# A change to a kernel

A Trainium2 kernel in raw Bass. Each change is traced through the code before it is run; then its result is given, and at the end why.

## The inputs

From the reference program:

~~~python
kernel_name = 'mk_flamingo_gated_d2_seqx_r4_0a4cf0'
~~~

The reference program's inputs, by name, type and shape:

~~~text
x: float32 [2, 1024, 256]
ctx_1024: float32 [2, 77, 256]
mask_BxS2_bf0: bool [2, 77]
g_xattn: float32 [2]
g_ffn: float32 [2]
L0_xattn_Wq: float32 [256, 256]
L0_xattn_bq: float32 [256]
L0_xattn_Wk: float32 [256, 256]
L0_xattn_bk: float32 [256]
L0_xattn_Wv: float32 [256, 256]
L0_xattn_bv: float32 [256]
L0_ffn_w_gate: float32 [768, 256]
L0_ffn_w_up: float32 [768, 256]
L0_ffn_w_down: float32 [256, 768]
L1_xattn_Wq: float32 [256, 256]
L1_xattn_bq: float32 [256]
L1_xattn_Wk: float32 [256, 256]
L1_xattn_bk: float32 [256]
L1_xattn_Wv: float32 [256, 256]
L1_xattn_bv: float32 [256]
L1_xattn_Wo: float32 [256, 256]
L1_xattn_bo: float32 [256]
L1_xattn_logit_scale: float32 [16]
L1_xattn_bias_table: float32 [257, 16]
L1_ffn_w_red: float32 [256, 16]
L1_ffn_wg: float32 [8, 16]
L1_ffn_W1: float32 [8, 256, 512]
L1_ffn_b1: float32 [8, 512]
L1_ffn_W2: float32 [8, 512, 256]
L1_ffn_b2: float32 [8, 256]
~~~

## The kernel

This version passes the check below. Parts that the changes do not touch are left out, as marked.

~~~python
import numpy as np
import concourse.bass as bass
from concourse import mybir
from contextlib import ExitStack
F32 = mybir.dt.float32
BF16 = mybir.dt.bfloat16
I16 = mybir.dt.int16
I32 = mybir.dt.int32
U8 = mybir.dt.uint8
ALU = mybir.AluOpType
ACT = mybir.ActivationFunctionType
AX = mybir.AxisListType
ds = bass.ds
P = 128
NB, S, D = 2, 1024, 256
NT = NB * S // P
TB = S // P
KEYS = 77
CH = D // P
H, HD = 16, 16
HK = H * KEYS
HQ = 4
HQK = HQ * KEYS
NQ = H // HQ
VE = 2 * HD
F = 768
FJ = F // P
BLK = 32
QB = 512
NQB = NB * S // QB
HB = QB // 2
E, HID, G = 8, 512, 16
# ... lines 33 to 38 left out
ROW = D + 2
# ... lines 40 to 50 left out
MX, MG, MZ, MU, MP = 1, 2, 3, 4, 5
CSC, K1, V1S, WRT_, WGT_, GMS = 1, 2, 3, 4, 5, 6
class Signals:
    def __init__(self, sem):
# ... lines 55 to 58 left out
        self.ld_l1 = sem("ld_l1")
# ... lines 60 to 68 left out
        self.pool_consts = sem("pool_consts")
# ... lines 70 to 73 left out
        self.k0_ps = sem("k0_ps")
        self.k0_sb = sem("k0_sb")
        self.a0_ps = sem("a0_ps")
        self.a0_sb = sem("a0_sb")
        self.v0_ps = sem("v0_ps")
        self.v0_sb = sem("v0_sb")
# ... lines 80 to 86 stand in the diff
        self.ext_sb = sem("ext_sb")
        self.wrT_sb = sem("wrT_sb")
        self.wss_sb = sem("wss_sb")
        self.wnorm_sb = sem("wnorm_sb")
        self.wgn_sb = sem("wgn_sb")
        self.wgT_sb = sem("wgT_sb")
        self.gm_sb = sem("gm_sb")
# ... lines 94 to 96 left out
        self.wsteps_sb = sem("wsteps_sb")
        self.wround_sb = sem("wround_sb")
        self.wq_sb = sem("wq_sb")
        self.wT_ps = sem("wT_ps")
        self.wT_sb = sem("wT_sb")
        self.mv_a = sem("mv_a")
# ... lines 103 to 109 stand in the diff
        self.xT_sb = sem("xT_sb")
        self.s0_ps = sem("s0_ps")
        self.nmax_a = sem("nmax_a")
        self.p0 = sem("p0")
        self.pT0_ps = sem("pT0_ps")
        self.pT0_sb = sem("pT0_sb")
        self.o0_ps = sem("o0_ps")
        self.x1_done = sem("x1_done")
        self.mv_b = sem("mv_b")
        self.rstd_b = sem("rstd_b")
        self.y_b = sem("y_b")
        self.y2T_ps = sem("y2T_ps")
# ... lines 122 to 128 stand in the diff
        self.gu_sb = sem("gu_sb")
        self.scal_g = sem("scal_g")
        self.sig_done = sem("sig_done")
        self.z_done = sem("z_done")
# ... lines 133 to 139 stand in the diff
        self.x2_done = sem("x2_done")
        self.mv_c = sem("mv_c")
        self.rstd_c = sem("rstd_c")
        self.y_c = sem("y_c")
        self.y3T_ps = sem("y3T_ps")
        self.y3T_sb = sem("y3T_sb")
# ... lines 146 to 199 left out
        self.act_step = sem("act_step")
# ... lines 201 to 205 left out
        self.eng, self.sem, self.base, self.n = eng, sem, 0, 0
# ... lines 207 to 210 left out
    def link(self, ins):
        self.eng.wait_ge(self.sem, self.mark(ins))
    def enter(self, i, per):
        self.done, self.per = self.base + self.n, per
# ... lines 215 to 218 left out
def flamingo_kernel(nc, a, out):
    ctx = ExitStack()
    with ctx:
        def sb(name, shape, dt=F32):
            return ctx.enter_context(nc.sbuf_tensor(name, shape, dt))
        def sem(name):
            return ctx.enter_context(nc.semaphore(name))
        bank = [ctx.enter_context(nc.psum_tensor(f"bank{i}", [P, 512], F32)) for i in range(8)]
        pb = [b[:, :] for b in bank]
        rows_d = nc.dram_tensor("token_rows", [NT * P, ROW], F32).ap()
        ext_d = nc.dram_tensor("bias_by_distance", [H, EXT], F32).ap()
        X = sb("x_rows", [P, NT, ROW])
        YT = sb("yT", [P, CH, NB * S])
        BIGG = sb("big_g", [P, FJ * NB * S])
        BIGU = sb("big_u", [P, FJ * NB * S])
        TMP = sb("tmp", [P, 6144])
        FW = sb("ffn_w", [P, 4608])
        GT = BIGG[:, :].rearrange("p (j n) -> p j n", j=FJ)
        UT_ = BIGU[:, :].rearrange("p (j n) -> p j n", j=FJ)
# ... lines 238 to 248 left out
        ident = sb("ident", [P, P])
        flipb = sb("flipb", [P, P], BF16)
        ones = sb("ones", [P, P])
        onesb = sb("onesb", [P, P], BF16)
        before = sb("before", [P, P], BF16)
        headof = sb("headof", [P, 8])
        expand = part(BIGU, 10880, [H, D])
        mhalf = sb("mhalf", [P, NT])
        half = sb("half", [E, 1])
        warm = sb("warm", [1, 1])
# ... lines 259 to 300 left out
        WUT = part(FW, 0, [P, CH, F])
        WGT = part(FW, CH * F, [P, CH, F])
        WDT = part(FW, 2 * CH * F, [P, FJ, D])
        WNI = part(BIGU, 0, [P, 48, BLK])
        wamax = sb("wamax", [P, 144])
        wscale = sb("wscale", [P, 144])
        wrec = sb("wrec", [P, 144])
        amY = sb("amY", [P, NT // 4])
        amG = sb("amG", [P, NQB * FJ])
        amU = sb("amU", [P, NQB * FJ])
# ... lines 311 to 316 stand in the diff
        nz = part(TMP, 0, [P, 2, HF], I16)
        nu = part(TMP, HF, [P, 2, HF], I16)
        y3 = part(TMP, 0, [P, 4, D])
        WK1 = part(BIGU, 9280, [P, CH, D])
        WV1 = part(BIGU, 9792, [P, CH, D])
# ... lines 322 to 324 left out
        bk1 = sb("bk1", [P, CH])
        bv1 = part(BIGU, 10304, [1, D])
        bo1 = sb("bo1", [P, D])
        ls = sb("ls", [H, 1])
        els = sb("els", [H, 1])
        hscale = sb("hscale", [H, 1])
        cscale = sb("cscale", [P, CH])
        keep8 = sb("keep8", [P, NB * KEYS], U8)
        keep = part(BIGU, 10560, [P, NB * KEYS])
        K1T = sb("k1T", [P, CH, NB * KEYS])
        KBD = sb("k_blockdiag", [P, NB * CH * 8, KEYS])
        V1 = sb("v1", [KEYS, NB * H, VE])
# ... lines 337 to 354 left out
        WR = part(BIGU, 11136, [P, CH, G])
        WRT = part(BIGU, 11168, [G, D])
        wg = sb("wg", [E, G])
        wg2 = sb("wg2", [E, G])
        wgn = sb("wgn", [E, G])
        wss = sb("wss", [E, 3])
        WGNT = sb("wgnT", [G, E])
        GM = sb("gm", [P, CH, 32])
        W1 = part(BIGG, 0, [P, E * CH, HID])
        W2 = part(BIGU, 0, [P, E * HJ, D])
        B1 = part(FW, 0, [P, E * HID])
# ... lines 366 to 417 left out
        def _(sp):
# ... lines 419 to 431 left out
            for n, g in enumerate(("g_xattn", "g_ffn")):
                sp.dma_start(gates[:, 2 * n:2 * n + 2], row(a[g]).to_broadcast([P, 2])).then_inc(s.ld_l0, 16)
# ... lines 434 to 441 left out
            sp.dma_start(WK1, chunks(a["L1_xattn_Wk"])).then_inc(s.ld_l1, 16)
            sp.dma_start(WV1, chunks(a["L1_xattn_Wv"])).then_inc(s.ld_l1, 16)
            sp.dma_start(WQ1[:, :, :], chunks(a["L1_xattn_Wq"])).then_inc(s.ld_l1, 16)
            sp.dma_start(WO1[:, :, :], chunks(a["L1_xattn_Wo"])).then_inc(s.ld_l1, 16)
            sp.dma_start(bq1[:, :], column(a["L1_xattn_bq"]), allow_slow_non_contiguous=True).then_inc(s.ld_l1, 16)
            sp.dma_start(bk1[:, :], column(a["L1_xattn_bk"]), allow_slow_non_contiguous=True).then_inc(s.ld_l1, 16)
            sp.dma_start(bv1, row(a["L1_xattn_bv"])).then_inc(s.ld_l1, 16)
            sp.dma_start(bo1[:, :], row(a["L1_xattn_bo"]).to_broadcast([P, D])).then_inc(s.ld_l1, 16)
            sp.dma_start(ls[:, :], a["L1_xattn_logit_scale"].rearrange("(h a) -> h a", a=1)).then_inc(s.ld_l1, 16)
            mask = a["mask_BxS2_bf0"].rearrange("b k -> (b k)").rearrange("(a n) -> a n", a=1)
            sp.dma_start(keep8[:, :], mask.to_broadcast([P, NB * KEYS])).then_inc(s.ld_l1, 16)
            sp.dma_start(mrow8[:, :], mask).then_inc(s.ld_l1, 16)
            sp.dma_start(WR, chunks(a["L1_ffn_w_red"])).then_inc(s.ld_l1, 16)
            sp.dma_start(wg[:, :], a["L1_ffn_wg"]).then_inc(s.ld_l1, 16)
            sp.dma_start(tab0[:, :], a["L1_xattn_bias_table"][0:1, :]).then_inc(s.ld_l1, 16)
# ... lines 457 to 465 left out
            sp.wait_ge(s.p_done, 2 + 2 * NQB)
# ... lines 467 to 477 left out
            sp.dma_start(B1, row(a["L1_ffn_b1"].rearrange("e h -> (e h)")).to_broadcast([P, E * HID])).then_inc(s.ld_b1, 16)
            sp.wait_ge(s.x3_done, NT)
            sp.dma_start(B2, row(a["L1_ffn_b2"].rearrange("e h -> (e h)")).to_broadcast([P, E * D])).then_inc(s.ld_b2, 16)
            rows_t = rows_d.rearrange("(t p) c -> p t c", p=P)
            sp.wait_ge(s.ln_row, 1)
            sp.dma_start(rows_t[:, 0:TB, :], X[:, 0:TB, :]).then_inc(s.row_stored0, 16)
            sp.dma_start(rows_t[:, TB + NEAR:NT, :], X[:, TB + NEAR:NT, :]).then_inc(s.row_stored1, 16)
            sp.wait_ge(s.ln_row, 2)
            sp.dma_start(rows_t[:, TB:TB + NEAR, :], X[:, TB:TB + NEAR, :]).then_inc(s.row_stored2, 16)
        @block.gpsimd
        def _(pool):
            c = Chain(pool, s.pool_step)
            c.link(pool.memset(ident[:, :], 0.0))
            c.link(pool.memset(ones[:, :], 1.0))
            c.link(pool.affine_select(out=ident[:, :], in_=ident[:, :], compare_op=ALU.not_equal, fill=1.0,
                                      base=0, pattern=[[-1, P]], channel_multiplier=1))
            pool.tensor_copy(onesb[:, :], ones[:, :])
# ... lines 495 to 497 left out
            pool.memset(half[:, :], 0.5)
            pool.memset(warm[:, :], 0.0)
            pool.memset(GM[:, :, :], 0.0)
            pool.memset(mhalf[:, :], -0.5).then_inc(s.consts, 1)
            c.link(pool.affine_select(out=headof[:, :], in_=ones[:, 0:8], compare_op=ALU.is_ge, fill=0.0,
                                      base=0, pattern=[[-HD, 8]], channel_multiplier=1))
            c.link(pool.affine_select(out=headof[:, :], in_=headof[:, :], compare_op=ALU.is_ge, fill=0.0,
                                      base=HD - 1, pattern=[[HD, 8]], channel_multiplier=-1))
            c.link(pool.memset(expand, 1.0))
            c.link(pool.affine_select(out=expand, in_=expand, compare_op=ALU.is_ge, fill=0.0,
                                      base=0, pattern=[[1, D]], channel_multiplier=-HD))
            c.link(pool.affine_select(out=expand, in_=expand, compare_op=ALU.is_ge, fill=0.0,
                                      base=HD - 1, pattern=[[-1, D]], channel_multiplier=HD))
            c.link(pool.affine_select(out=before[:, :], in_=onesb[:, :], compare_op=ALU.is_gt, fill=0.0,
                                      base=0, pattern=[[1, P]], channel_multiplier=-1))
            c.link(pool.affine_select(out=earlier[:, :, :], in_=ones[:, 0:E * E].rearrange("p (a b) -> p a b", a=E),
# ... lines 514 to 525 left out
            pool.tensor_copy(rank[:, :], rank_i).then_inc(s.pool_consts, 1)
            def rstds(t, mv_ready, done, per):
                pool.wait_ge(mv_ready, t + 4)
                pool.sem_inc(s.pool_past, 1)
                c.link(pool.tensor_scalar(ve[:, :], mv[:, :, 1], EPS, None, ALU.add))
                pool.tensor_tensor(rstd[:, :], ve[:, :], mhalf[:, 0:4], ALU.pow).then_inc(done, 1)
            def rstds_of(a, b, ready, done, n):
                pool.wait_ge(ready, n)
                c.link(pool.tensor_scalar(ve4[:, a:b], mv4[:, a:b, 1], EPS, None, ALU.add))
                pool.tensor_tensor(rstd4[:, a:b], ve4[:, a:b], mhalf[:, a:b], ALU.pow).then_inc(done, 1)
            def quantised(n, part_):
                b = slice(48 * n, 48 * (n + 1))
                if part_ == 0:
                    pool.wait_ge(s.wstep_sb, n + 1)
                    if n:
                        pool.wait_ge(s.wq_sb, n)
                    pool.tensor_tensor(WNI, WN[:, b, :], wrec[:, b].unsqueeze(2).to_broadcast([P, 48, BLK]),
                                       ALU.mult).then_inc(s.wsteps_sb, 1)
                else:
                    pool.wait_ge(s.wround_sb, n + 1)
                    (pool.tensor_tensor(WN[:, b, :], WNI, wscale[:, b].unsqueeze(2).to_broadcast([P, 48, BLK]),
                                              ALU.mult)).then_inc(s.wq_sb, 1)
# ... lines 548 to 550 left out
            rstds_a(1)
            for g in range(NT // 4):
                rstds(4 * g, s.mv_b, s.rstd_b, 2)
                if g < 2:
                    rstds_a(g + 2)
                if g == 0:
# ... lines 557 to 570 stand in the diff
            for b in range(NB):
                pool.tensor_copy(mask16[:, b, :].rearrange("p (h k) -> p h k", h=H),
                                 mrow3[:, b, :].unsqueeze(1).to_broadcast([1, H, KEYS]))
            pool.wait_ge(s.y2T_ps, 2 * NQB)
            for k in range(3):
                f3 = far3[:, k, :].rearrange("p (h k) -> p h k", h=H)
                ins = pool.tensor_copy(f3, tab0[:, :].unsqueeze(2).to_broadcast([1, H, KEYS]))
                if k < 2:
                    c.link(ins)
                    c.link(pool.tensor_tensor(tab0[:, :], tab0[:, :], f3[:, :, 0], ALU.subtract))
            ins.then_inc(s.const_sb, 1)
# ... lines 582 to 593 stand in the diff
                for ci in range(CH):
                    n = (b * CH + ci) * 8
                    last = pool.tensor_tensor(KBD[:, n:n + 8, :],
# ... lines 597 to 602 stand in the diff
            with pool.Fori(0, NT // 4) as i:
                c.enter(i, 1)
                rstds(4 * i, s.mv_c, s.rstd_c, 1)
            c.leave(NT // 4)
            pool.wait_ge(s.wo_sb, 1)
            pool.wait_ge(s.y_c, NT)
            pool.tensor_tensor(X[:, :, 0:D], X[:, :, 0:D], bo1[:, :].unsqueeze(1).to_broadcast([P, NT, D]),
                               ALU.add).then_inc(s.bo_added, 1)
# ... lines 611 to 650 left out
        def _(act):
            c = Chain(act, s.act_step)
            def copy(out_, in_, ready, n, done, **k):
                act.wait_ge(ready, n)
                act.activation(out_, in_, ACT.Copy, **k).then_inc(done, 1)
# ... lines 656 to 659 left out
            copy(CTXT, pb[0][:, 0:2 * NB * KEYS].rearrange("p (c n) -> p c n", c=CH), s.ctxT_ps, 1, s.ctxT_sb)
# ... lines 661 to 664 left out
            copy(A0[:, :, :], pb[3][:, 0:2 * NB * KEYS].rearrange("p (c n) -> p c n", c=CH), s.a0_ps, 1, s.a0_sb)
            copy(R0, pb[3][:, 320:320 + NB * KEYS], s.a0_ps, 1, s.a0_sb)
            copy(V0[:, :, :], pb[4][0:KEYS, :].rearrange("p (b n) -> p b n", b=NB), s.v0_ps, 1, s.v0_sb,
                 scale=tg[0:KEYS, 0:1])
            def xT_out(g):
                for ci in range(CH):
                    copy(xTa[:, ci, :], pb[ci], s.xT_ps, CH * g + ci + 1, s.xT_sb)
            def weights0(g):
                act.wait_ge(s.nmax_a, g + 1)
                for u in range(4):
                    act.activation(pa[:, u, :], s0[:, u, :], ACT.Exp, bias=nmax[:, u:u + 1],
                                   accum_out=den[:, g % 2, u:u + 1]).then_inc(s.p0, 1)
            def weights0T(g):
                copy(pTa.rearrange("k u p -> k (u p)"), pb[3][0:KEYS, :], s.pT0_ps, g + 1, s.pT0_sb)
            def y2T_out(g):
                for ci in range(CH):
                    copy(YT[:, ci, g * QB:(g + 1) * QB], pb[6 + ci], s.y2T_ps, CH * g + ci + 1, s.y2T_sb)
# ... lines 682 to 688 left out
            for g in range(NT // 4):
                weights0T(g)
                if g < NT // 4 - 1:
                    weights0(g + 1)
                if g < NT // 4 - 2:
                    xT_out(g + 2)
                if g == 1:
# ... lines 696 to 709 stand in the diff
            for q in range(NQB):
                if q == 1:
                    rounded(1)
                if q == 2:
# ... lines 714 to 729 stand in the diff
            with act.Fori(0, NQB) as q:
                c.enter(q, 2)
                for h in range(2):
                    act.wait_ge(s.z_done, 2 * q + h + 1)
                    n3 = ng[:, h, :].rearrange("p (j n) -> p j n", j=3)
                    c.link(act.activation(n3, GT[:, 3 * h:3 * h + 3, ds(q * QB, QB)], ACT.Copy,
                                          scale=sc[:, 13:14]))
                    act.activation(sig[:, h, :], ng[:, h, :], ACT.Sigmoid, scale=sc[:, 12:13]).then_inc(s.sig_done, 1)
                    for j in range(3 * h, 3 * h + 3):
                        copy(UT_[:, j, ds(q * QB, QB)], pb[j], s.gu_ps, FJ * (NQB + q) + j + 1, s.gu_sb)
            c.leave(NQB)
            act.wait_ge(s.scal_z, 1)
            with act.Fori(0, NQB) as q:
                for h in range(2):
                    act.wait_ge(s.p_done, 2 * q + h + 1)
                    act.activation(nz[:, h, :].rearrange("p (j n) -> p j n", j=3),
                                   GT[:, 3 * h:3 * h + 3, ds(q * QB, QB)], ACT.Copy, scale=sc[:, 15:16])
                    act.wait_ge(s.scal_u, 1)
                    act.activation(nu[:, h, :].rearrange("p (j n) -> p j n", j=3),
                                   UT_[:, 3 * h:3 * h + 3, ds(q * QB, QB)], ACT.Copy,
                                   scale=sc[:, 17:18]).then_inc(s.nzu_done, 1)
            def ints(q):
                copy(UT_[:, :, ds(q * HB, HB)], GT[:, :, ds(q * HB, HB)], s.tq_p, q + 1, s.no_done, bias=-MAGIC)
# ... lines 753 to 758 left out
            def y3_out(q):
                for u in range(4):
                    o = position(4 * q + u) * P
                    ps = pb[u if q == NQB - 1 else 4 + u]
                    copy(YT[:, :, o:o + P], ps[:, 0:D].rearrange("p (c n) -> p c n", c=CH),
                         s.y3T_ps, 4 + 4 * q + u + 1, s.y3T_sb)
            with act.Fori(0, 2 * NQB) as q:
                ints(q)
            for q in range(NQB):
                if q == NQB - 1:
                    queries(0)
                y3_out(q)
            def weightsT(t, m):
                copy(pT[:, m // NQ, (m % NQ) * 512:(m % NQ + 1) * 512], pb[6 + m % 2][0:KEYS, :],
                     s.pT_ps, NQ * t + m + 1, s.pT_sb)
            def heads_out(t, u):
                copy(oT[:, u, :], pb[u], s.oT_ps, t + u + 1, s.oT_sb)
            def attended(t, u):
                copy(attT[:, u, :], pb[5][:, 0:D], s.attT_ps, t + u + 1, s.attT_sb)
            def pair(t, first=False, last=False):
                for k in range(2 * NQ):
                    if k >= 2:
                        weightsT(t, k - 2)
                    elif not first:
                        weightsT(t - 2, k + 6)
# ... lines 784 to 791 left out
                    act.activation(e4, e4, ACT.Exp).then_inc(s.e_exp, 1)
# ... lines 793 to 799 left out
            for k in range(2):
                weightsT(NT - 2, k + 6)
# ... lines 802 to 815 left out
            act.activation(LX, LX, ACT.Exp).then_inc(s.ex_sb, 1)
# ... lines 817 to 850 left out
        def _(dve):
            c = Chain(dve, s.dve_step)
            def stats(tiles, ready, after=None):
                if after is not None:
                    dve.wait_ge(*after)
                    dve.sem_inc(s.dve_past, 1)
                marks = [c.mark(dve.bn_stats(stat[:, u, :], x)) for u, x in enumerate(tiles)]
                dve.wait_ge(s.dve_step, marks[3])
                dve.sem_inc(s.dve_past, 1)
# ... lines 860 to 863 left out
            def rows(t):
                return X[:, ds(t, 1), 0:D].rearrange("p a d -> p (a d)")
            def moments0(g):
# ... lines 867 to 870 left out
                for u in range(4):
                    c.mark(dve.bn_stats(stat0[:, u, :], X[:, 4 * g + u, 0:D]))
# ... lines 873 to 875 left out
            def scores0(g):
# ... lines 877 to 881 left out
                for u in range(4):
                    c.mark(dve.scalar_tensor_tensor(s0[:, u, :], pb[2][:, u * KEYS:(u + 1) * KEYS],
                                                    rstd4[:, 4 * g + u:4 * g + u + 1], R0[:, b * KEYS:(b + 1) * KEYS],
                                                    ALU.mult, ALU.add))
                dve.wait_ge(s.dve_step, c.base + c.n)
                dve.tensor_reduce(nmax[:, :], s0, AX.X, ALU.max, negate=True).then_inc(s.nmax_a, 1)
            def weight_steps(n):
                b = slice(48 * n, 48 * (n + 1))
                c.link(dve.tensor_reduce(wamax[:, b], WN[:, b, :], AX.X, ALU.max, apply_absolute_value=True))
                c.link(dve.tensor_scalar(wscale[:, b], wamax[:, b], 1.0 / 7.0, TINY, ALU.mult, ALU.max))
                dve.reciprocal(wrec[:, b], wscale[:, b]).then_inc(s.wstep_sb, 1)
            def y2_in(g):
# ... lines 894 to 896 left out
                for u in range(4):
                    normalise(u, y2a[:, u, :], X[:, 4 * g + u, 0:D]).then_inc(s.y_b, 1)
                dve.wait_ge(s.y_b, 4 * g + 4)
                c.mark(dve.tensor_reduce(amY[:, g:g + 1], y2a, AX.XY, ALU.max, apply_absolute_value=True))
            dve.wait_ge(s.wq0T_ps, 1)
            c.link(dve.tensor_reduce(wqm, pb[1].rearrange("p (c n) -> p c n", c=CH), AX.X, ALU.add))
# ... lines 903 to 905 left out
            for ci in range(CH):
                ins = dve.tensor_scalar(K0T[:, ci, :], pb[2][:, ci * NB * KEYS:(ci + 1) * NB * KEYS],
                                        bk0[:, ci:ci + 1], D ** -0.5, ALU.add, ALU.mult)
# ... lines 909 to 913 left out
            for g in range(NT // 4):
# ... lines 915 to 917 left out
                c.link(dve.reciprocal(rden[:, :], den[:, g % 2, :]))
                for u in range(4):
                    x = X[:, 4 * g + u, 0:D]
                    dve.wait_ge(s.o0_ps, 4 * g + (2 if u < 2 else 4))
                    dve.scalar_tensor_tensor(x, pb[4 + u // 2][:, u % 2 * D:(u % 2 + 1) * D], rden[:, u:u + 1], x,
                                             ALU.mult, ALU.add).then_inc(s.x1_done, 1)
# ... lines 924 to 933 stand in the diff
                if unit is None:
                    scalar(k, amax, ALU.mult, 1.0 / QMAX, ALU.max, TINY)
                    c.link(dve.reciprocal(sc[:, k + 1:k + 2], sc[:, k:k + 1]))
                else:
                    scalar(k, amax, ALU.mult, unit)
                    scalar(k, sc[:, k:k + 1], ALU.mult, 1.0 / QMAX, ALU.max, TINY)
# ... lines 940 to 947 stand in the diff
                dve.tensor_scalar(YT[:, :, q * QB:(q + 1) * QB], YT[:, :, q * QB:(q + 1) * QB], sc[:, 11:12], MAGIC,
# ... lines 949 to 960 stand in the diff
                c.enter(q, FJ)
                for j in range(FJ):
                    dve.wait_ge(s.gu_sb, FJ + FJ * q + j + 1)
                    c.mark(dve.tensor_reduce(amG[:, ds(FJ * q + j, 1)], GT[:, j, ds(q * QB, QB)], AX.X, ALU.max,
                                             apply_absolute_value=True))
# ... lines 966 to 988 stand in the diff
                dve.wait_ge(s.sig_done, 2 * q + h + 1)
                return c.mark(dve.tensor_scalar(sig[:, h, :], sig[:, h, :], (U16 - 1) / U16, MAGIC / U16,
                                                ALU.min, ALU.add))
            def gated(q, h, mark):
                dve.wait_ge(s.dve_step, mark)
                dve.scalar_tensor_tensor(GT[:, half(h), ds(q * QB, QB)], sig[:, h, :].rearrange("p (j n) -> p j n", j=3),
                                         MAGIC / U16, ng[:, h, :].rearrange("p (j n) -> p j n", j=3),
                                         ALU.subtract, ALU.mult).then_inc(s.z_done, 1)
            def largest_gated(q, h):
                dve.wait_ge(s.z_done, 2 + 2 * q + h + 1)
                c.mark(dve.tensor_reduce(amZ[:, ds(2 * q + h, 1)], GT[:, half(h), ds(q * QB, QB)], AX.XY, ALU.max,
                                         apply_absolute_value=True))
            def largest_up(q, h):
                for j in range(3 * h, 3 * h + 3):
                    dve.wait_ge(s.gu_sb, FJ + FJ * (NQB + q) + j + 1)
                    c.mark(dve.tensor_reduce(amU[:, ds(FJ * q + j, 1)], UT_[:, j, ds(q * QB, QB)], AX.X, ALU.max,
                                             apply_absolute_value=True))
            with dve.Fori(0, NQB) as q:
                c.enter(q, FJ + 4)
# ... lines 1008 to 1015 left out
            c.leave(NQB)
            dve.wait_ge(s.dve_step, c.base)
            dve.tensor_reduce(sc[:, 4:5], amZ[:, :], AX.X, ALU.max).then_inc(s.am_sb, 1)
            dve.tensor_reduce(sc[:, 6:7], amU[:, :], AX.X, ALU.max).then_inc(s.am_sb, 1)
            dve.wait_ge(s.ar_sb, MZ)
            dve.sem_inc(s.p_done, 2)
            step_of(14, sc[:, 5:6], sc[:, 12:13])
            dve.sem_inc(s.scal_z, 1)
            dve.wait_ge(s.ar_sb, MU)
            step_of(16, sc[:, 7:8], sc[:, 10:11])
            dve.sem_inc(s.scal_u, 1)
            scalar(18, sc[:, 14:15], ALU.mult, sc[:, 16:17])
            with dve.Fori(0, NQB) as q:
                c.enter(q, 2)
                for h in range(2):
                    dve.wait_ge(s.nzu_done, 2 * q + h + 1)
                    dve.tensor_tensor(GT[:, half(h), ds(q * QB, QB)], nz[:, h, :].rearrange("p (j n) -> p j n", j=3),
                                      nu[:, h, :].rearrange("p (j n) -> p j n", j=3), ALU.mult).then_inc(s.p_done, 1)
                for h in range(2):
                    dve.wait_ge(s.p_done, 2 + 2 * q + h + 1)
                    c.mark(dve.tensor_reduce(amP[:, ds(2 * q + h, 1)], GT[:, half(h), ds(q * QB, QB)], AX.XY, ALU.max,
                                             apply_absolute_value=True))
            c.leave(NQB)
            dve.wait_ge(s.dve_step, c.base)
            dve.tensor_reduce(sc[:, 8:9], amP[:, :], AX.X, ALU.max).then_inc(s.am_sb, 1)
            dve.wait_ge(s.ar_sb, MP)
            step_of(19, sc[:, 9:10], sc[:, 18:19])
            with dve.Fori(0, 2 * NQB) as q:
                b = GT[:, :, ds(q * HB, HB)]
                dve.tensor_scalar(b, b, sc[:, 20:21], MAGIC, ALU.mult, ALU.add).then_inc(s.tq_p, 1)
            scalar(21, sc[:, 19:20], ALU.mult, tg[:, 2:3])
            with dve.Fori(0, NT // 4) as i:
                c.enter(i, 4)
                t = 4 * i
                for u in range(4):
                    dve.wait_ge(s.dn_ps, t + u + 1)
                    dve.scalar_tensor_tensor(rows(t + u), pb[u][:, 0:D], sc[:, 21:22], rows(t + u),
                                             ALU.mult, ALU.add).then_inc(s.x2_done, 1)
# ... lines 1054 to 1059 left out
            def head_out(t, u):
                dve.wait_ge(s.o_ps, t + u + 1)
                o = pb[u][:, 0:H * VE].rearrange("p (h d) -> p h d", d=VE)
                c.link(dve.reciprocal(rd[:, u, :], o[:, :, HD]))
                dve.tensor_tensor(att[:, u, :].rearrange("p (h d) -> p h d", d=HD), o[:, :, 0:HD],
                                  rd[:, u, :].unsqueeze(2).to_broadcast([P, H, HD]), ALU.mult).then_inc(s.att_sb, 1)
            def residual(t, tile, u):
                dve.wait_ge(s.wo_ps, t + u + 1)
                dve.tensor_tensor(rows(tile + u), pb[5][:, 0:D], rows(tile + u), ALU.add).then_inc(s.x3_done, 1)
            def moments(t, tile):
                dve.wait_ge(s.x3_done, t + 2)
                dve.sem_inc(s.dve_past, 1)
# ... lines 1072 to 1074 left out
                dve.sem_inc(s.dve_past, 1)
# ... lines 1076 to 1079 left out
            def pair(t, before):
                for k in range(2 * NQ):
# ... lines 1082 to 1093 left out
                    dve.tensor_tensor(e_[:, u, hq * HQK:(hq + 1) * HQK].rearrange("p (h k) -> p h k", h=HQ), s4,
                                      m4.unsqueeze(2).to_broadcast([P, HQ, KEYS]), ALU.subtract).then_inc(s.e_sub, 1)
# ... lines 1096 to 1187 left out
            dve.scalar_tensor_tensor(sid, tok, -float(P), gone, ALU.add, ALU.add).then_inc(s.owner_sb, 1)
# ... lines 1189 to 1192 left out
            def bias1(u, i):
                e = dve.value_load(EXPS[0:1, ds(2 * i + u, 1)], min_val=0, max_val=E - 1)
                dve.wait_ge(s.h_ps, 2 * i + u + 1)
                dve.tensor_tensor(hb[:, u, :], pb[2 + u], B1[:, ds(e * HID, HID)], ALU.add).then_inc(s.hb_sb, 1)
# ... lines 1197 to 1199 left out
            def result(u, i, first=False):
# ... lines 1201 to 1206 left out
                dve.scalar_tensor_tensor(res[:, u, :], ob[:, u, :], coef_s[:, ds(2 * i + u, 1)], row[:, 0:D],
                                         ALU.mult, ALU.add).then_inc(s.res_sb, 1)
# ... lines 1209 to 1215 left out
            dve.sem_inc(s.res_sb, 2)
# ... lines 1217 to 1229 left out
        def _(pe):
            def mm(out_, lhsT, rhs, first, last):
                return pe.matmul(out_, lhsT=lhsT, rhs=rhs, start=first, stop=last)
# ... lines 1233 to 1244 left out
            def keysT(ps, w, done):
                for dj in range(CH):
                    for ci in range(CH):
                        ins = mm(ps[:, dj * NB * KEYS:(dj + 1) * NB * KEYS], w[:, ci, dj * P:(dj + 1) * P],
                                 CTXT[:, ci, :], ci == 0, ci == CH - 1)
                ins.then_inc(done, 1)
            def values(ps, w, bias, done):
                for b in range(NB):
                    for ci in range(CH):
                        mm(ps[0:KEYS, b * D:(b + 1) * D], CTXT[:, ci, b * KEYS:(b + 1) * KEYS], w[:, ci, :], ci == 0, False)
                    ins = mm(ps[0:KEYS, b * D:(b + 1) * D], ones[0:1, 0:KEYS], bias, False, True)
                ins.then_inc(done, 1)
            pe.wait_ge(s.ctxT_sb, 1)
            keysT(pb[2], WK0, s.k0_ps)
            values(pb[4], WV0, bv0, s.v0_ps)
            pe.wait_ge(s.wq0T_sb, CH)
            pe.wait_ge(s.k0_sb, 1)
            for ci in range(CH):
                for dj in range(CH):
                    mm(pb[3][:, ci * NB * KEYS:(ci + 1) * NB * KEYS], WQ0T[:, dj, ci * P:(ci + 1) * P], K0T[:, dj, :],
                       dj == 0, dj == CH - 1)
            for dj in range(CH):
                ins = mm(pb[3][:, 320:320 + NB * KEYS], bq0[:, dj:dj + 1].to_broadcast([P, P]), K0T[:, dj, :],
                         dj == 0, dj == CH - 1)
            ins.then_inc(s.a0_ps, 1)
            def transposed(ps, y, done):
                for ci in range(CH):
                    ins = pe.transpose(ps[:, ci * P:(ci + 1) * P], y[:, ci * P:(ci + 1) * P], ident[:, :])
                ins.then_inc(done, 1)
            def x_in(g):
                if g % 2 == 0:
                    pe.wait_ge((s.ld_x, s.ld_x1)[g // 2], 16)
                if g:
                    pe.wait_ge(s.xT_sb, CH * g)
                for ci in range(CH):
                    for u in range(4):
                        ins = pe.transpose(pb[ci][:, u * P:(u + 1) * P], X[:, 4 * g + u, ci * P:(ci + 1) * P], ident[:, :])
                    ins.then_inc(s.xT_ps, 1)
            def scores0(g):
                sl = slice(4 * g // TB * KEYS, (4 * g // TB + 1) * KEYS)
                pe.wait_ge(s.xT_sb, CH * (g + 1))
                if g:
                    pe.wait_ge(s.nmax_a, g)
                for u in range(4):
                    for ci in range(CH):
                        ins = mm(pb[2][:, u * KEYS:(u + 1) * KEYS], xTa[:, ci, u * P:(u + 1) * P], A0[:, ci, sl],
                                 ci == 0, ci == CH - 1)
                ins.then_inc(s.s0_ps, 1)
            def weights0T(g):
                for u in range(4):
                    pe.wait_ge(s.p0, 4 * g + u + 1)
                    ins = pe.transpose(pb[3][0:KEYS, u * P:(u + 1) * P], pa[:, u, :], ident[:, :])
                ins.then_inc(s.pT0_ps, 1)
            def attended0(g):
                pe.wait_ge(s.pT0_sb, g + 1)
                if g:
                    pe.wait_ge(s.x1_done, 4 * g)
                for u in range(4):
                    mm(pb[4 + u // 2][:, u % 2 * D:(u % 2 + 1) * D], pTa[:, u, :], V0[:, 4 * g // TB, :],
                       True, True).then_inc(s.o0_ps, 1)
            def y2_in(g):
# ... lines 1306 to 1308 left out
                for ci in range(CH):
                    for u in range(4):
                        ins = pe.transpose(pb[6 + ci][:, u * P:(u + 1) * P], y2a[:, u, ci * P:(ci + 1) * P], ident[:, :])
# ... lines 1312 to 1315 left out
            scores0(0)
            x_in(1)
            for g in range(NT // 4):
                weights0T(g)
                if g < NT // 4 - 1:
                    scores0(g + 1)
# ... lines 1322 to 1375 stand in the diff
                    for j in range(FJ):
                        pe.wait_ge(s.gu_sb, FJ * (n * NQB + q) + j + 1)
                        for ci in range(CH):
                            ins = mm(pb[j], w[:, ci, j * P:(j + 1) * P], YT[:, ci, ds(q * QB, QB)], ci == 0, ci == CH - 1)
                        ins.then_inc(s.gu_ps, 1)
            def down(q):
                for u in range(4):
# ... lines 1383 to 1386 left out
                    for j in range(FJ):
                        ins = mm(pb[u][:, 0:D], UT_[:, j, t * P:(t + 1) * P], WDT[:, j, :], j == 0, j == FJ - 1)
                    ins.then_inc(s.dn_ps, 1)
            def queries(t):
                for dj in range(CH):
                    for ci in range(CH):
                        ins = mm(pb[4][:, dj * 2 * P:(dj + 1) * 2 * P], WQ1[:, ci, dj * P:(dj + 1) * P],
                                 YT[:, ci, ds(t * P, 2 * P)], ci == 0, ci == CH - 1)
                ins.then_inc(s.q_ps, 2)
            def y3_in(q):
                for u in range(4):
# ... lines 1398 to 1400 left out
                    transposed(pb[u if q == NQB - 1 else 4 + u], y3[:, u, :], s.y3T_ps)
            pe.wait_ge(s.gu_sb, FJ + 2 * FJ * NQB)
            pe.sem_inc(s.y3T_ps, 4)
            for q in range(NQB):
# ... lines 1405 to 1407 left out
            pe.wait_ge(s.y3T_sb, 4 * NQB - 7)
            queries(0)
            y3_in(NQB - 1)
            def scores(b, k, near):
                u, hq = k // NQ, k % NQ
                ps = pb[2 + k % 2][:, 0:HQK]
                cols = slice(hq * HQK, (hq + 1) * HQK)
                ci, n = hq // 2, (b * CH + hq // 2) * 8 + (hq % 2) * HQ
                mm(ps, qT[:, ci, u * P:(u + 1) * P], KBD[:, n:n + HQ, :].rearrange("p h k -> p (h k)"), True, False)
                if near:
                    for m in range(3):
                        mm(ps, flipb[:, :], BN[:, 3 * u + m, cols], False, False)
                ins = mm(ps, onesb[0:1 if near else 4, :], CM[0:1 if near else 4, b, cols], False, True)
                ins.then_inc(s.s_ps, 1)
            def weightsT(t, k):
                u, hq = k // NQ, k % NQ
                pe.wait_ge(s.e_exp, NQ * t + k + 1)
                for h in range(HQ):
                    ins = pe.transpose(pb[6 + k % 2][0:KEYS, h * P:(h + 1) * P],
                                       e_[:, u, hq * HQK + h * KEYS:hq * HQK + (h + 1) * KEYS], ident[:, :])
                ins.then_inc(s.pT_ps, 1)
            def heads(b, t, k):
                u, hq = k // NQ, k % NQ
                pe.wait_ge(s.pT_sb, NQ * t + k + 1)
                for g in range(HQ):
                    h = hq * HQ + g
                    ins = mm(pb[u][g * VE:(g + 1) * VE, hq * P:(hq + 1) * P], V1[:, b * H + h, :],
# ... lines 1435 to 1437 left out
            def tokens_back(t, u):
                pe.wait_ge(s.oT_sb, t + u + 1)
                for hq in range(NQ):
                    ins = pe.transpose(pb[u][:, hq * P:(hq + 1) * P], oT[:, u, hq * P:(hq + 1) * P], ident[:, :])
# ... lines 1442 to 1445 left out
            def project(t, u):
                pe.wait_ge(s.attT_sb, t + u + 1)
                for ci in range(CH):
                    ins = mm(pb[5][:, 0:D], attT[:, u, ci * P:(ci + 1) * P], WO1[:, ci, :], ci == 0, ci == CH - 1)
# ... lines 1450 to 1506 left out
            def logits_back(g):
                pe.wait_ge(s.lT_sb, g + 1)
                pe.transpose(pb[6][:, g * P:(g + 1) * P], lT[:, g % 2, :], ident[:, :]).then_inc(s.lg_ps, 1)
# ... lines 1510 to 1595 left out
~~~

## The check

Each version is built for the chip and then run in the instruction-level simulator with its race detector on. The run must end, and the outputs must be finite and agree with the reference within bounds. A version can fail by a data race, a semaphore race, a deadlock, NaN or inf, wrong values, a read of memory that it has not written, or a refusal by the build. The simulator fills memory that was never written with NaN and refuses most reads of bytes that still belong to an earlier tile.

## Change 1, to the kernel above

~~~diff
--- before.py
+++ after.py
@@ -80,7 +80,6 @@
         self.els_sb = sem("els_sb")
         self.hsc_sb = sem("hsc_sb")
         self.l1_ps = sem("l1_ps")
-        self.csc_sb = sem("csc_sb")
         self.k1_sb = sem("k1_sb")
         self.v1_sb = sem("v1_sb")
         self.kbd_sb = sem("kbd_sb")
@@ -103,7 +102,8 @@
         self.rstd_a = sem("rstd_a")
         self.keep_sb = sem("keep_sb")
         self.slots_sb = sem("slots_sb")
-        self.wn_sb = sem("wn_sb")
+        self.wdT_ps = sem("wdT_ps")
+        self.wdT_sb = sem("wdT_sb")
         self.scal_u = sem("scal_u")
         self.wqm_sb = sem("wqm_sb")
         self.xT_ps = sem("xT_ps")
@@ -122,7 +122,6 @@
         self.y2T_sb = sem("y2T_sb")
         self.am_sb = sem("am_sb")
         self.ar_sb = sem("ar_sb")
-        self.scal_x = sem("scal_x")
         self.tq_y = sem("tq_y")
         self.nq = sem("nq")
         self.gu_ps = sem("gu_ps")
@@ -133,7 +132,6 @@
         self.scal_z = sem("scal_z")
         self.nzu_done = sem("nzu_done")
         self.p_done = sem("p_done")
-        self.scal_p = sem("scal_p")
         self.tq_p = sem("tq_p")
         self.no_done = sem("no_done")
         self.dn_ps = sem("dn_ps")
@@ -311,6 +309,7 @@
         amZ = sb("amZ", [P, 2 * NQB])
         amP = sb("amP", [P, 2 * NQB])
         sc = sb("scalars", [P, 32])
+        diag = sb("diag", [P, P])
         HF = 3 * QB
         ng = part(TMP, 0, [P, 2, HF], I16)
         sig = part(TMP, 2 * HF, [P, 2, HF])
@@ -557,14 +556,15 @@
                     quantised(0, 0)
                 if g == 1:
                     quantised(0, 1)
-            pool.wait_ge(s.ld_l1, 16 * 14)
-            pool.tensor_scalar(keep, keep8[:, :], -1.0, 1.0, ALU.mult, ALU.add).then_inc(s.keep_sb, 1)
+                    pool.wait_ge(s.ld_l1, 16 * 14)
+                    pool.tensor_scalar(keep, keep8[:, :], -1.0, 1.0, ALU.mult, ALU.add).then_inc(s.keep_sb, 1)
+                    pool.wait_ge(s.wss_sb, 1)
+                    pool.tensor_tensor(wss[:, 1:2], wss[:, 0:1], half[:, :], ALU.pow).then_inc(s.wnorm_sb, 1)
             def all_max(n):
                 pool.wait_ge(s.am_sb, n)
                 k = 2 * (n - 1)
                 pool.partition_all_reduce(sc[:, k + 1:k + 2], sc[:, k:k + 1], P,
                                           bass.bass_isa.ReduceOp.max).then_inc(s.ar_sb, 1)
-            all_max(MX)
             quantised(1, 0)
             c.link(pool.tensor_scalar(mrow, mrow8[:, :], NEG, None, ALU.mult))
             mrow3 = mrow.rearrange("p (b k) -> p b k", b=NB)
@@ -582,12 +582,9 @@
             pool.wait_ge(s.ld_ext, 16)
             c.link(pool.tensor_copy(ext[:, 0:MAXD - 1], tabT[:, 0:1].to_broadcast([H, MAXD - 1])))
             pool.tensor_copy(ext[:, MAXD - 1:EXT], tabT[:, 0:EXT - MAXD + 1]).then_inc(s.ext_sb, 1)
-            pool.wait_ge(s.wss_sb, 1)
-            pool.tensor_tensor(wss[:, 1:2], wss[:, 0:1], half[:, :], ALU.pow).then_inc(s.wnorm_sb, 1)
             quantised(1, 1)
             quantised(2, 0)
             quantised(2, 1)
-            all_max(MG)
             pool.wait_ge(s.k1_sb, 1)
             K1B = K1T[:, :, :].rearrange("p c (b k) -> p c b k", b=NB)
             for b in range(NB):
@@ -597,6 +594,7 @@
                                               K1B[:, ci, b, :].unsqueeze(1).to_broadcast([P, 8, KEYS]),
                                               headof[:, :].unsqueeze(2).to_broadcast([P, 8, KEYS]), ALU.mult)
             last.then_inc(s.kbd_sb, 1)
+            all_max(MG)
             all_max(MZ)
             all_max(MU)
             all_max(MP)
@@ -696,14 +694,20 @@
                     rounded(0)
                 if g:
                     y2T_out(g - 1)
-            act.wait_ge(s.ld_l1, 16 * 14)
-            act.activation(els[:, :], ls[:, :], ACT.Exp).then_inc(s.els_sb, 1)
+                if g == 0:
+                    act.wait_ge(s.ld_l1, 16 * 14)
+                    act.activation(els[:, :], ls[:, :], ACT.Exp).then_inc(s.els_sb, 1)
+                if g == NT // 4 - 1:
+                    copy(V1[:, :, 0:HD], pb[1][0:KEYS, :].rearrange("p (n d) -> p n d", d=HD), s.l1_ps, V1S, s.v1_sb)
+                    copy(WRT, pb[2][0:G, 0:D], s.l1_ps, WRT_, s.wrT_sb)
             for g in range(3):
-                copy(FW[:, (3 + g) * 512:(4 + g) * 512], pb[g], s.wT_ps, g + 1, s.wT_sb)
+                copy(FW[:, (3 + g) * 512:(4 + g) * 512], pb[3 + g], s.wT_ps, g + 1, s.wT_sb)
+            copy(WGNT[:, :], pb[2][0:G, D:D + E], s.l1_ps, WGT_, s.wgT_sb)
+            copy(GM[:, :, 0:E], pb[2][:, 2 * D - CH * E:2 * D].rearrange("p (c e) -> p c e", c=CH), s.l1_ps, GMS, s.gm_sb)
             y2T_out(NT // 4 - 1)
+            act.sem_inc(s.gu_sb, FJ)
             for q in range(NQB):
                 copy(YT[:, :, q * QB:(q + 1) * QB], YT[:, :, q * QB:(q + 1) * QB], s.tq_y, q + 1, s.nq, bias=-MAGIC)
-            act.sem_inc(s.gu_sb, FJ)
             act.wait_ge(s.pool_consts, 1)
             def gate_out(q, j):
                 copy(GT[:, j, q * QB:(q + 1) * QB], pb[j], s.gu_ps, FJ * q + j + 1, s.gu_sb)
@@ -714,16 +718,12 @@
                     rounded(2)
                 if q == 2:
                     act.wait_ge(s.wq_sb, 3)
+                if q == 3:
+                    act.activation(warm[:, :], warm[:, :], ACT.Sigmoid)
                 for j in range(FJ):
                     gate_out(q, j)
-            for g in range(6):
-                w = g if g < 3 else g + 3
-                copy(FW[:, w * 512:(w + 1) * 512], pb[(2, 3, 4)[g % 3]], s.wT_ps, 3 + g + 1, s.wT_sb)
-            copy(V1[:, :, 0:HD], pb[7][0:KEYS, :].rearrange("p (n d) -> p n d", d=HD), s.l1_ps, V1S, s.v1_sb)
-            copy(WRT, pb[0][0:G, 0:D], s.l1_ps, WRT_, s.wrT_sb)
-            copy(WGNT[:, :], pb[0][0:G, D:D + E], s.l1_ps, WGT_, s.wgT_sb)
-            copy(GM[:, :, 0:E], pb[1][:, 0:CH * E].rearrange("p (c e) -> p c e", c=CH), s.l1_ps, GMS, s.gm_sb)
-            act.activation(warm[:, :], warm[:, :], ACT.Sigmoid)
+            for g in range(3):
+                copy(FW[:, g * 512:(g + 1) * 512], pb[(6, 7, 0)[g]], s.wT_ps, 3 + g + 1, s.wT_sb)
             act.wait_ge(s.ld_const, 16 * 7)
             act.wait_ge(s.ext_stored, 16)
             act.wait_ge(s.scal_g, 1)
@@ -924,10 +924,32 @@
                 stats([X[:, 4 * g + u, 0:D] for u in range(4)], s.mv_b, (s.x1_done, 4 * g + 4))
                 if g < 2:
                     moments0(g + 2)
+                if g == 2:
+                    dve.wait_ge(s.wnorm_sb, 1)
+                    c.link(dve.tensor_scalar(wss[:, 1:2], wss[:, 1:2], 1e-4, None, ALU.max))
+                    c.link(dve.reciprocal(wss[:, 2:3], wss[:, 1:2]))
+                    dve.tensor_scalar(wgn[:, :], wg[:, :], wss[:, 2:3], None, ALU.mult).then_inc(s.wgn_sb, 1)
+                    dve.memset(V1[:, :, HD:HD + 1], 1.0)
+                    dve.memset(V1[:, :, HD + 1:VE], 0.0)
+                if g == 3:
+                    dve.wait_ge(s.l1_ps, K1)
+                    c.link(dve.tensor_copy(cscale[:, :], pb[0][:, 0:CH]))
+                    dve.wait_ge(s.keep_sb, 1)
+                    for ci in range(CH):
+                        o = CH + ci * NB * KEYS
+                        c.link(dve.tensor_scalar(K1T[:, ci, :], pb[0][:, o:o + NB * KEYS],
+                                                 bk1[:, ci:ci + 1], cscale[:, ci:ci + 1], ALU.add, ALU.mult))
+                    dve.tensor_tensor(K1T[:, :, :], K1T[:, :, :], keep.unsqueeze(1).to_broadcast([P, CH, NB * KEYS]),
+                                      ALU.mult).then_inc(s.k1_sb, 1)
                 y2_in(g)
                 if g == 0:
                     dve.wait_ge(s.ld_ffn, 16 * 3)
                     weight_steps(0)
+                if g == 1:
+                    dve.wait_ge(s.els_sb, 1)
+                    dve.tensor_scalar(hscale[:, :], els[:, :], 4.0, HD ** -0.5, ALU.min, ALU.mult).then_inc(s.hsc_sb, 1)
+                    c.link(dve.tensor_tensor(wg2[:, :], wg[:, :], wg[:, :], ALU.mult))
+                    dve.tensor_reduce(wss[:, 0:1], wg2[:, :], AX.X, ALU.add).then_inc(s.wss_sb, 1)
             def scalar(k, in_, op0, s1, op1=None, s2=None):
                 c.link(dve.tensor_scalar(sc[:, k:k + 1], in_, s1, s2, op0, op1 if op1 is not None else ALU.bypass))
             def step_of(k, amax, unit):
@@ -940,8 +962,10 @@
                     c.link(dve.reciprocal(sc[:, k + 1:k + 2], sc[:, k:k + 1]))
                     scalar(k + 1, sc[:, k + 1:k + 2], ALU.mult, unit)
             dve.wait_ge(s.dve_step, c.base + c.n)
-            dve.tensor_reduce(sc[:, 0:1], amY[:, :], AX.X, ALU.max).then_inc(s.am_sb, 1)
+            c.link(dve.tensor_reduce(sc[:, 0:1], amY[:, :], AX.X, ALU.max))
+            dve.tensor_scalar(diag[:, :], ident[:, :], sc[:, 0:1], None, ALU.mult).then_inc(s.am_sb, 1)
             dve.wait_ge(s.ar_sb, MX)
+            c.link(dve.tensor_reduce(sc[:, 1:2], pb[0][:, 0:P], AX.X, ALU.max))
             step_of(10, sc[:, 1:2], None)
             dve.wait_ge(s.y2T_sb, CH * NQB)
             for q in range(NQB):
@@ -949,12 +973,6 @@
                                   ALU.mult, ALU.add).then_inc(s.tq_y, 1)
             weight_steps(1)
             weight_steps(2)
-            dve.wait_ge(s.els_sb, 1)
-            dve.tensor_scalar(hscale[:, :], els[:, :], 4.0, HD ** -0.5, ALU.min, ALU.mult).then_inc(s.hsc_sb, 1)
-            c.link(dve.tensor_tensor(wg2[:, :], wg[:, :], wg[:, :], ALU.mult))
-            dve.tensor_reduce(wss[:, 0:1], wg2[:, :], AX.X, ALU.add).then_inc(s.wss_sb, 1)
-            dve.memset(V1[:, :, HD:HD + 1], 1.0)
-            dve.memset(V1[:, :, HD + 1:VE], 0.0)
             c.link(dve.tensor_scalar(WO1[:, :, :], WO1[:, :, :], tg[:, 1:2], None, ALU.mult))
             dve.tensor_scalar(bo1[:, :], bo1[:, :], tg[:, 1:2], None, ALU.mult).then_inc(s.wo_sb, 1)
             with dve.Fori(0, NQB) as q:
@@ -966,23 +984,13 @@
             c.leave(NQB)
             dve.wait_ge(s.dve_step, c.base)
             dve.tensor_reduce(sc[:, 2:3], amG[:, :], AX.X, ALU.max).then_inc(s.am_sb, 1)
-            dve.wait_ge(s.l1_ps, CSC)
-            c.link(dve.tensor_copy(cscale[:, :], pb[5][:, 0:CH]))
-            dve.wait_ge(s.l1_ps, K1)
-            dve.wait_ge(s.keep_sb, 1)
-            for ci in range(CH):
-                c.link(dve.tensor_scalar(K1T[:, ci, :], pb[6][:, ci * NB * KEYS:(ci + 1) * NB * KEYS],
-                                         bk1[:, ci:ci + 1], cscale[:, ci:ci + 1], ALU.add, ALU.mult))
-            dve.tensor_tensor(K1T[:, :, :], K1T[:, :, :], keep.unsqueeze(1).to_broadcast([P, CH, NB * KEYS]),
-                              ALU.mult).then_inc(s.k1_sb, 1)
-            dve.wait_ge(s.wnorm_sb, 1)
-            c.link(dve.tensor_scalar(wss[:, 1:2], wss[:, 1:2], 1e-4, None, ALU.max))
-            c.link(dve.reciprocal(wss[:, 2:3], wss[:, 1:2]))
-            dve.tensor_scalar(wgn[:, :], wg[:, :], wss[:, 2:3], None, ALU.mult).then_inc(s.wgn_sb, 1)
             dve.wait_ge(s.ar_sb, MG)
             step_of(12, sc[:, 3:4], sc[:, 10:11])
             dve.sem_inc(s.z_done, 2)
             dve.sem_inc(s.scal_g, 1)
+            for g in range(3):
+                dve.wait_ge(s.wdT_ps, g + 1)
+                dve.tensor_copy(FW[:, (6 + g) * 512:(7 + g) * 512], pb[3 + g]).then_inc(s.wdT_sb, 1)
             def half(h):
                 return slice(3 * h, 3 * h + 3)
             def rounded(q, h):
@@ -1322,54 +1330,59 @@
                 attended0(g)
                 if g < NT // 4 - 2:
                     x_in(g + 2)
+                if g == 2:
+                    pe.wait_ge(s.ld_l1, 16 * 14)
+                    pe.wait_ge(s.pool_consts, 1)
+                    pe.wait_ge(s.hsc_sb, 1)
+                    pe.wait_ge(s.xT_sb, CH * NT // 4)
+                    for ci in range(CH):
+                        ins = mm(pb[0][:, ci:ci + 1], expand[:, ci * P:(ci + 1) * P], hscale[:, :], True, True)
+                    ins.then_inc(s.l1_ps, 1)
+                    keysT(pb[0][:, CH:CH + 2 * NB * KEYS], WK1, s.l1_ps)
+                    values(pb[1], WV1, bv1, s.l1_ps)
+                if g == 3:
+                    for ci in range(CH):
+                        ins = pe.transpose(pb[2][0:G, ci * P:(ci + 1) * P], WR[:, ci, :], ident[:, :])
+                    ins.then_inc(s.l1_ps, 1)
                 if g:
                     y2_in(g - 1)
             WF = TMP[:, 0:4608]
             src = [1536 + j * D + ci * P for ci in range(CH) for j in range(FJ)]
             src += [j * D + ci * P for ci in range(CH) for j in range(FJ)]
             src += [3072 + o * F + j * P for j in range(FJ) for o in range(CH)]
-            def weightsT(w, ps):
+            def weightsT(w, ps, done):
                 for k in range(4):
                     ins = pe.transpose(ps[:, k * P:(k + 1) * P], WF[:, src[4 * w + k]:src[4 * w + k] + P], ident[:, :])
-                ins.then_inc(s.wT_ps, 1)
+                ins.then_inc(done, 1)
             pe.wait_ge(s.wq_sb, 1)
-            pe.wait_ge(s.xT_sb, CH * NT // 4)
+            pe.wait_ge(s.x1_done, NT)
             for g in range(3):
-                weightsT(3 + g, pb[g])
+                weightsT(3 + g, pb[3 + g], s.wT_ps)
+            pe.wait_ge(s.wgn_sb, 1)
+            pe.wait_ge(s.wrT_sb, 1)
+            pe.transpose(pb[2][0:G, D:D + E], wgn[:, :], ident[0:E, 0:E]).then_inc(s.l1_ps, 1)
+            pe.wait_ge(s.wgT_sb, 1)
+            for ci in range(CH):
+                o = 2 * D - (CH - ci) * E
+                ins = mm(pb[2][:, o:o + E], WRT[:, ci * P:(ci + 1) * P], WGNT[:, :], True, True)
+            ins.then_inc(s.l1_ps, 1)
             y2_in(NT // 4 - 1)
+            pe.wait_ge(s.am_sb, MX)
+            mm(pb[0][:, 0:P], ones[:, :], diag[:, :], True, True).then_inc(s.ar_sb, 1)
             pe.wait_ge(s.wT_sb, 3)
+            pe.wait_ge(s.gm_sb, 1)
             pe.wait_ge(s.y2T_sb, CH * NQB)
-            def layer1_operands():
-                pe.wait_ge(s.gu_sb, FJ + FJ * NQB)
-                pe.wait_ge(s.wq_sb, 3)
-                for g in range(6):
-                    if g >= 3:
-                        pe.wait_ge(s.wT_sb, 3 + g - 2)
-                    weightsT(g if g < 3 else g + 3, pb[(2, 3, 4)[g % 3]])
-                pe.wait_ge(s.ld_l1, 16 * 14)
-                pe.wait_ge(s.pool_consts, 1)
-                pe.wait_ge(s.hsc_sb, 1)
-                for ci in range(CH):
-                    ins = mm(pb[5][:, ci:ci + 1], expand[:, ci * P:(ci + 1) * P], hscale[:, :], True, True)
-                ins.then_inc(s.l1_ps, 1)
-                keysT(pb[6], WK1, s.l1_ps)
-                values(pb[7], WV1, bv1, s.l1_ps)
-                for ci in range(CH):
-                    ins = pe.transpose(pb[0][0:G, ci * P:(ci + 1) * P], WR[:, ci, :], ident[:, :])
-                ins.then_inc(s.l1_ps, 1)
-                pe.wait_ge(s.wgn_sb, 1)
-                pe.wait_ge(s.wrT_sb, 1)
-                pe.transpose(pb[0][0:G, D:D + E], wgn[:, :], ident[0:E, 0:E]).then_inc(s.l1_ps, 1)
-                pe.wait_ge(s.wgT_sb, 1)
-                for ci in range(CH):
-                    ins = mm(pb[1][:, ci * E:(ci + 1) * E], WRT[:, ci * P:(ci + 1) * P], WGNT[:, :], True, True)
-                ins.then_inc(s.l1_ps, 1)
-                pe.wait_ge(s.gm_sb, 1)
-                pe.wait_ge(s.k1_sb, 1)
-                pe.wait_ge(s.wT_sb, 9)
             for n, w in enumerate((WGT, WUT)):
                 if n:
-                    layer1_operands()
+                    pe.wait_ge(s.wq_sb, 3)
+                    pe.wait_ge(s.gu_sb, FJ + FJ * NQB - FJ + 1)
+                    for g in range(3):
+                        weightsT(g, pb[(6, 7, 0)[g]], s.wT_ps)
+                    pe.wait_ge(s.gu_sb, FJ + FJ * NQB)
+                    for g in range(3):
+                        weightsT(6 + g, pb[3 + g], s.wdT_ps)
+                    pe.wait_ge(s.wT_sb, 6)
+                    pe.wait_ge(s.wdT_sb, 3)
                 with pe.Fori(0, NQB) as q:
                     if n == 0:
                         pe.wait_ge(s.nq, q + 1)
~~~

### Trace

Step 1. The hunks, in order.
- Semaphores: `csc_sb`, `wn_sb`, `scal_x`, `scal_p` go; `wdT_ps`, `wdT_sb` come.
- New SBUF `diag` [128,128] fp32 (512 bytes per partition).
- Pool: the `keep` and `wnorm` work moves into `g == 1`; `all_max(MX)` goes; `all_max(MG)` moves after `kbd_sb`.
- ACT: `els` moves to g == 0, the V1 and WRT copies to g == 3. The first weight copies read banks 3-5. WGNT and GM now come from bank 2. `gu_sb += FJ` moves earlier. After the gate loop only three copies remain, from banks 6, 7, 0.
- DVE: wgn, V1 memsets, K1T, hscale and wss move into the layer-0 loop. The MX maximum goes through `diag` and bank 0. Three copies of the down weights follow `scal_g`.
- PE: layer-1 operands move to g == 2 and g == 3 (banks 0, 1, 2), wgn and GM to just after that loop (bank 2); `ones × diag` is added; the nine groups of transposes split into `wT_ps` (6) and `wdT_ps` (3).

Step 2. Can the moved layer-1 work deadlock? PE at g=2 waits `ld_l1` 224, `pool_consts`, `hsc_sb` 1 and `xT_sb` 2*16/4 = 8. SP issues 14 loads on `ld_l1`. `hsc_sb` comes from DVE at g=1, after `els_sb`, which ACT gives at g=0. Pool at g=1 waits `wss_sb`, also from the end of DVE g=1. DVE's y2 work of g=1 needs `rstd_b`, given by `rstds(4*g, ...)` earlier in the same Pool trip, and the `rstds_a` calls precede the new waits too. DVE at g=2 waits `wnorm_sb` from Pool g=1. DVE at g=3 waits `l1_ps` 2 from PE g=2 and `keep_sb` from Pool g=1. All point backwards, so no cycle shows.

Step 3. Do the `l1_ps` numbers agree? PE increments: cscale 1, keys 2, values 3, WR transposes 4, wgn 5, GM 6. The constants are CSC=1, K1=2, V1S=3, WRT_=4, WGT_=5, GMS=6, so every wait matches.

Step 4. Bank 0 and bank 1 at g=2. `x_in(3)` was issued at g=1 and `xT_sb` 8 says all eight copies have left banks 0 and 1. cscale takes columns 0-1, the keys 2-309. The groups run one after the other, so no `first_mm` cuts an open group. DVE waits K1, after both. The next PE write of bank 0 is the `diag` matmul behind `am_sb` 1, which DVE gives after its linked reads of bank 0. Ordered.

Step 5. Bank 2. The WR transposes at g=3 overwrite the area of `scores0(3)`. `weights0T(3)` in that trip waits `p0`, which needs `nmax_a` 4, which follows DVE's reads. The wgn transpose (columns 256-263) waits `wrT_sb`; GM (496-511) waits `wgT_sb`; the gate loop waits `gm_sb`. The early `gu_sb` credit is covered by these waits. V1's read of bank 1 precedes WRT's copy on ACT, whose queue the Trainium skill's PSUM page calls strict FIFO; PE waits `wrT_sb`. GM's memset by Pool precedes `pool_consts`, on which PE waited before `l1_ps` could reach 6.

Step 6. Is the new maximum right? `ident * sc[:, 0:1]` has value k at (k,k); ones-transposed times it puts all 128 values on every row; DVE takes the row maximum. `sc[:, 0:1]` is linked before use as a scalar. `ar_sb` gets its 1 from PE, and Pool's next increment needs `am_sb` 2, which DVE gives only after `wait_ge(s.ar_sb, MX)`. One PSUM input, legal. No mixed semaphore count.

Step 7. Banks of the later transposes. PE waits `gu_sb` 6+24-6+1 = 25, so gate copy q=3, j=0 has left bank 0; banks 6 and 7 were freed by `y2T_sb` 8. Down transposes into banks 3-5 wait `gu_sb` 30. The up loop waits `wT_sb` 6 and `wdT_sb` 3. PSUM is clean.

Step 8. Which SBUF bytes do those transposes read, and who overwrites them next? `WF = TMP[:, 0:4608]`. Entries 24 to 35 of `src` are `3072 + o * F + j * P`, from 3072 to 3072+768+640 = 4480, each 128 wide. So `weightsT(6..8)` reads TMP columns 3072-4607. `sig = part(TMP, 2 * HF, [P, 2, HF])` with HF = 3*512 = 1536 starts at 3072 (offsets are in fp32 columns, as `WGT = part(FW, CH * F, ...)` shows), so `sig[:, 0, :]` is 3072-4607: exactly the same bytes.

Step 9. What orders ACT's sigmoid after PE's reads? Earlier ACT itself did the six copies, the last waiting `wT_ps` 9, before its z loop. Now ACT's loop `for g in range(3)` waits only to `wT_ps` 6. Then come `ld_const`, `ext_stored`, `scal_g` 1. The loop's first trip, q=0, h=0, waits `z_done` 1, writes `ng`, then writes `sig[:, 0, :]`.
DVE's order is:
`dve.sem_inc(s.z_done, 2)`
`dve.sem_inc(s.scal_g, 1)`
and only then `dve.wait_ge(s.wdT_ps, g + 1)`. Both credits therefore leave before DVE has learnt anything of the down transposes.

Step 10. Could another path close it? `scal_g` needs `ar_sb` 2, Pool's `all_max(MG)`, behind `am_sb` 2, `kbd_sb`'s work and the quantising; `am_sb` 2 needs the last gate copy, `gu_sb` 30. PE's down transposes start on that same `gu_sb` 30. The two branches part there and do not meet before the sigmoid. `ext_stored` hangs on a DMA of Pool's `ext`. PE's earlier `wT_ps` 6 is issued before the down transposes. ACT's wait on `gu_ps` for `UT_` copies stands after the sigmoid in the same trip, too late for h=0. Nothing orders the pair.

Step 11. Does the same happen to `ng`? It occupies columns 0-1535 (I16, 2*1536), read by `weightsT(3..5)`; ACT has waited `wT_ps` 3 for those. Columns 1536-3071 are covered by `wT_ps` 6. Only the down weights are exposed. The BIGU parts (`WK1`, `keep`, `WRT`) are read before the up loop and `UT_` writes wait `gu_ps` of that loop, behind `wdT_sb` 3, so these hold.

Step 12. Weighing. In time the Pool reduction between the branches is likely longer than twelve transposes, so the values may well come out right. The missing order is there on every schedule, though, and a race detector that follows semaphores should report it. The forecast is a data race between PE's read of TMP 3072-4607 and ACT's write of `sig[:, 0, :]`. A pass remains possible only if the detector judges by observed overlap.

Verdict before the run: it fails with a data race (chance of passing: 10 in 100).

### Result

The version failed with a data race.

~~~text
RaceCondition: Single-core race (core 0)
WRITE(tmp) without proper synchronization with prior op READ(tmp) which is PE instruction #243, but this WRITE is only synchronized with PE instructions through #242.
Prior Instruction I-3331 :  PE Matmult wait:S[gu_sb]>=30 out=[dt.float32@bank3_set:[[512, 128], [1, 128]]] in=[dt.float32@ident_set:[[128, 128], [1, 128]], dt.float32@tmp_set+3072:[[6144, 128], [1, 128]]] start_tensor_calc=True stop_tensor_calc=True is_transpose=True tile_size=(128, 128) tile_position=(0, 0) 
Current Instruction I-667 : ACT Activation wait:S[act_step]>=R[Activation_tmp_664] out=[dt.float32@tmp_set+3072:[[6144, 128], [1, 1536]]] in=[dt.int16@tmp_set:[[12288, 128], [1, 1536]], 0, dt.float32@scalars_set+12:[[32, 128], [1, 1]], 0] func=ActivationFunctionType.Sigmoid  update:S[sig_done]++1
~~~

## Trying a fix

Steps 8 to 10 found this fault. The prior READ is PE #243, behind `gu_sb` 30, at `tmp` column 3072: the first transpose of `weightsT(6)`. The current WRITE is ACT I-667, 1536 columns from 3072, ordered only through #242. ACT needs a wait on `wdT_ps` 3 before its z loop.

~~~diff
--- before.py
+++ after.py
@@ -727,4 +727,5 @@
             act.wait_ge(s.ld_const, 16 * 7)
             act.wait_ge(s.ext_stored, 16)
+            act.wait_ge(s.wdT_ps, 3)
             act.wait_ge(s.scal_g, 1)
             with act.Fori(0, NQB) as q:
~~~

The third `wdT_ps` increment sits on PE's last down transpose, so every read of columns 3072-4607 precedes ACT's first sigmoid. PE's path to it needs `wq_sb` 3 and `gu_sb` 30, both given before ACT reaches the new wait, so no cycle arises. The total of 3 matches three groups, and DVE's waits on the same semaphore are unaffected. What weighs against it is a second fault the first one hid, perhaps in bytes whose owners stand in left-out lines. Chance of passing: 86 in 100.

The patched version passed the check.

The pass confirms that the wait orders PE's down transposes before ACT's `sig` writes; the patched version was not run on a chip. It cures the fault and leaves the three copies on DVE. It gives up only the overlap of ACT's first `ng` conversion with those transposes. Another place to mend is DVE, with its `z_done` and `scal_g` credits moved below its `wdT_ps` waits; that version was not run.

## Why change 1 failed

In the passing kernel ACT itself copied all nine weight groups, so its wait for `wT_ps` 9 covered every read of TMP by the transposes before its first Sigmoid. Moving three copies to DVE took that protection away.

The rule comes from the Trainium skill's architecture page: engines run in parallel, and unsynchronised access to the same memory is a real hazard. A chip has the same missing order. If the Sigmoid wrote before the transposes read, down weights would be wrong; timing may hide that (not run).

The trace in hindsight. The forecast was right. Step 9 decided it, and step 10 found no other path. Step 10 rests on left-out lines where it says `ext_stored` "hangs on a DMA of Pool's `ext`"; the increment is not printed. Step 12's "likely longer" for the Pool reduction is a guess. The message bears on step 12's doubt whether the detector needs observed overlap: it words the fault as missing synchronization and mentions no overlap. The patched version, which differs from the failing one only by the one wait, is consistent with steps 2 to 7 in the simulator.

To carry over. When copies out of PSUM move to another engine, check whether the old engine's waits for them also protected a later write of its own into the transposes' source buffer, here `sig` over TMP.
